# A change to a kernel

A Trainium2 kernel in Tile for eight cores. Each change is traced through the code before it is run; then its result is given, and at the end why.

## The inputs

From the reference program:

~~~python
kernel_name = 'mk_decoder_postln_d1_seqx_r8_0e14db'
~~~

The reference program's inputs, by name, type and shape, before any split over the cores:

~~~text
x: bfloat16 [32, 56, 128]
ctx_1024: bfloat16 [32, 1500, 128]
L0_attn_w_attn: bfloat16 [128, 384]
L0_attn_b_attn: bfloat16 [384]
L0_attn_w_proj: bfloat16 [128, 128]
L0_attn_b_proj: bfloat16 [128]
L0_xattn_wq: bfloat16 [128, 128]
L0_xattn_wk: bfloat16 [128, 128]
L0_xattn_wv: bfloat16 [128, 128]
L0_xattn_wo: bfloat16 [128, 128]
L0_xattn_rel_bias: bfloat16 [32, 16]
L0_ffn_w1_w: bfloat16 [512, 128]
L0_ffn_w1_s: bfloat16 [512]
L0_ffn_w2_w: bfloat16 [512, 128]
L0_ffn_w2_s: bfloat16 [512]
L0_ffn_h1_w: bfloat16 [512, 512]
L0_ffn_h1_s: bfloat16 [512]
L0_ffn_h2_w: bfloat16 [512, 512]
L0_ffn_h2_s: bfloat16 [512]
L0_ffn_w3_w: bfloat16 [128, 512]
L0_ffn_w3_s: bfloat16 [128]
~~~

## The kernel

This version passes the check below. Lines that stand in the diff are not repeated here, as marked.

~~~python
import ml_dtypes
import numpy as np
import concourse.bass as bass
# ... lines 4 to 21 stand in the diff
    if a < 8:
# ... lines 23 to 409 stand in the diff
~~~

## The check

Each version is built for the chip and then run in the instruction-level simulator with its race detector on. The run must end, and the outputs must be finite and agree with the reference within bounds. A version can fail by a data race, a semaphore race, a deadlock, NaN or inf, wrong values, a read of memory that it has not written, or a refusal by the build. The simulator fills memory that was never written with NaN and refuses most reads of bytes that still belong to an earlier tile. Tile gives a tile its slot at its first write; tiles of one tag take their slots in the order in which the code first writes them, while other ready work may be reordered; a deadlock over slots is found when the kernel is built.

## Change 1, to the kernel above

~~~diff
--- before.py
+++ after.py
@@ -4,18 +4,24 @@
 from concourse import mybir
 BF = mybir.dt.bfloat16
 F32 = mybir.dt.float32
+I32 = mybir.dt.int32
+ET = mybir.EngineType
 ACTF = mybir.ActivationFunctionType
 ALU = mybir.AluOpType
+AX = mybir.AxisListType
 NB, T, D, S, H = 4, 56, 128, 1500, 16
 NT, P = 12, 125
 EPS = 1e-5
 CORES = ("core_a", "core_b", "hbm")
-NEAR = 305
 def input_shard_spec():
-    return {
+    spec = {
         "x": (CORES, None, None),
         "ctx_1024": (CORES, None, None),
     }
+    for n in ("w1", "w2", "h1", "h2", "w3"):
+        spec[f"L0_ffn_{n}_w"] = (CORES, None)
+        spec[f"L0_ffn_{n}_s"] = (CORES,)
+    return spec
 def _bucket(rp):
     b = 16 if rp > 0 else 0
     a = abs(rp)
@@ -23,387 +29,552 @@
         return b + a
     return b + 7 + sum(a >= lim for lim in (8, 12, 16, 23, 32, 46, 64, 91))
 def _consts():
-    c = np.zeros((128, 256 + NEAR), np.float32)
+    c = np.zeros((128, 362), np.float32)
     c[:, 0:128] = np.eye(128)
     for t in range(112):
         for s in range(112):
             if t // 56 != s // 56 or s > t:
                 c[t, 128 + s] = -1e12
     for p in range(128):
-        c[p, 240 + p // 8] = 1.0
-    for d in range(NEAR):
-        c[_bucket(d - 55), 256 + d] += 1.0
-        c[31, 256 + d] -= 1.0
-    return c.astype(ml_dtypes.bfloat16)
+        c[p, 240 + (p % 64) // 8] = 1.0
+        c[p, 248 + (p // 8) % 2] = 1.0
+    for k in range(56):
+        c[k, 250 + 56 + k] = 1.0
+    o = np.zeros((128, 308), np.float32)
+    for i in range(4):
+        for col in range(308):
+            o[i * 32 + _bucket(col + 3 - i - 55), col] += 1.0
+            o[i * 32 + 31, col] -= 1.0
+    return c.astype(ml_dtypes.bfloat16), o.astype(ml_dtypes.bfloat16)
 def kernel(tc, ins, outs):
+    nc = tc.nc
+    c1, c2 = _consts()
+    cblob = nc.inline_tensor(c1, name="kconsts")
+    oblob = nc.inline_tensor(c2, name="konehot")
+    with (
+        tc.sbuf_pool(name="cst", bufs=1) as cp,
+        tc.sbuf_pool(name="wk", bufs=3) as wp,
+        tc.manual_schedule(engines={ET.PE, ET.Activation, ET.DVE}),
+    ):
+        _body(tc, ins, outs, cp, wp, cblob, oblob)
+def _body(tc, ins, outs, cp, wp, cblob, oblob):
     nc = tc.nc
     pe, act, dve, pool, sp = nc.tensor, nc.scalar, nc.vector, nc.gpsimd, nc.sync
     x, ctx = ins["x"], ins["ctx_1024"]
     out = outs[0]
-    cblob = nc.inline_tensor(_consts(), name="kconsts")
-    with (
-        tc.sbuf_pool(name="cst", bufs=1) as cp,
-        tc.sbuf_pool(name="wk", bufs=3) as wp,
-        tc.psum_pool(name="sc", bufs=2) as scp,
-        tc.psum_pool(name="ms", bufs=3) as msp,
-        tc.psum_pool(name="pv", bufs=1) as pvp,
-    ):
-        act.preload_act_table_set("natural_log_exp_and_others")
-        def big():
-            return scp.tile([128, 2, 512], F32, name="sc", tag="sc")
-        def misc(shape, dt=F32):
-            return msp.tile(shape, dt, name="ms", tag="ms")
-        def load(eng, shape, src, name, dt=BF):
-            t = cp.tile(shape, dt, name=name)
-            eng.dma_start(out=t[:], in_=src)
-            return t
-        xn = load(sp, [112, 2, 128], x[:, :, :].rearrange("(j i) t c -> (i t) j c", j=2), "xn")
-        cst = load(act, [128, 256 + NEAR], cblob[:, :], "cst")
-        wat = load(sp, [128, 384], ins["L0_attn_w_attn"][:, :], "wat")
-        wqx = load(act, [128, 128], ins["L0_xattn_wq"][:, :], "wqx")
-        wkx = load(sp, [128, 128], ins["L0_xattn_wk"][:, :], "wkx")
-        batt = load(pool, [128, 3], ins["L0_attn_b_attn"][:].rearrange("(k p) -> p k", p=128), "batt")
-        bprj = load(pool, [1, 128], ins["L0_attn_b_proj"][:].unsqueeze(0), "bprj")
-        wpj = load(act, [128, 128], ins["L0_attn_w_proj"][:, :], "wpj")
-        rel = load(pool, [32, 16], ins["L0_xattn_rel_bias"][:, :], "rel")
-        ident = cst[:, 0:128]
-        mask = cst[0:112, 128:240]
-        hmask = cst[:, 240:256]
-        oneh = cst[0:32, 256 : 256 + NEAR]
-        ctxn = [cp.tile([P, NT, 128], BF, name=f"ctxn{b}") for b in range(NB)]
-        ctxT = [cp.tile([128, NT, 128], BF, name=f"ctxT{b}") for b in range(NB)]
-        vaug = [cp.tile([128, NT, H, 9], BF, name=f"vaug{b}") for b in range(NB)]
-        def load_ctx(b, e1, e2):
-            e1.dma_start(out=ctxn[b][:, 0:2, :], in_=ctx[b, 0:250, :].rearrange("(j p) c -> p j c", p=P))
-            e2.dma_start(out=ctxn[b][:, 2:12, :], in_=ctx[b, 250:1500, :].rearrange("(p j) c -> p j c", p=P))
-        load_ctx(0, sp, act)
-        wvx = load(sp, [128, 128], ins["L0_xattn_wv"][:, :], "wvx")
-        load_ctx(1, sp, sp)
-        wox = cp.tile([64, 2, 128], BF, name="wox")
-        for par in range(2):
-            pool.dma_start(
-                out=wox[:, par, :],
-                in_=ins["L0_xattn_wo"][:, :].rearrange("(w q d) c -> q w d c", q=2, d=8)[par],
-            )
-        w1n = load(sp, [128, 4, 128], ins["L0_ffn_w1_w"][:, :].rearrange("(p m) i -> p m i", m=4), "w1n")
-        w2n = load(sp, [128, 4, 128], ins["L0_ffn_w2_w"][:, :].rearrange("(p m) i -> p m i", m=4), "w2n")
-        load_ctx(2, sp, sp)
-        h1n = load(sp, [128, 4, 512], ins["L0_ffn_h1_w"][:, :].rearrange("(p m) i -> p m i", m=4), "h1n")
-        h2n = load(sp, [128, 4, 512], ins["L0_ffn_h2_w"][:, :].rearrange("(p m) i -> p m i", m=4), "h2n")
-        w3n = load(sp, [128, 512], ins["L0_ffn_w3_w"][:, :], "w3n")
-        load_ctx(3, sp, sp)
-        scl = cp.tile([128, 4, 4], BF, name="scl")
-        for k, nm in enumerate(("w1", "w2", "h1", "h2")):
-            pool.dma_start(out=scl[:, k, :], in_=ins[f"L0_ffn_{nm}_s"][:].rearrange("(p m) -> p m", m=4))
-        s3 = load(pool, [128, 1], ins["L0_ffn_w3_s"][:].unsqueeze(1), "s3")
-        eps = cp.tile([128, 1], F32, name="eps")
-        pool.memset(eps[:], EPS)
-        ones1 = cp.tile([1, 112], BF, name="ones1")
-        pool.memset(ones1[:], 1.0)
-        battf = cp.tile([128, 3], F32, name="battf")
-        pool.tensor_copy(battf[:], batt[:])
-        for b in range(NB):
-            pool.memset(ctxT[b][:, :, P:128], 0.0)
-            pool.memset(vaug[b][:, :, :, 8:9], 1.0)
-        NW = 4
-        wts = [cp.tile([P, H, 64], BF, name=f"wt{i}") for i in range(NW)]
-        for i in range(NW):
-            pool.memset(wts[i][:, :, 56:64], 1.0)
-        def ln_rstd(ps, n):
-            st = wp.tile([112, 2, 6], F32, name="st", tag="st")
-            mv = wp.tile([112, 2, 2], F32, name="mv", tag="mv")
-            rs = wp.tile([112, 2], F32, name="rs", tag="rs")
-            for j in range(n):
-                dve.bn_stats(st[:, j, :], ps[j])
-                dve.bn_aggr(mv[:, j, :], st[:, j, :])
-            act.activation(rs[:, 0:n], mv[:, 0:n, 1], ACTF.Ln, bias=eps[0:112, :])
-            act.activation(rs[:, 0:n], rs[:, 0:n], ACTF.Exp, scale=-0.5)
-            return mv, rs
-        xTp = misc([128, 2, 112], BF)
-        for j in range(2):
-            pe.transpose(xTp[:, j, :], xn[:, j, :], ident[0:112, 0:112])
-        xT = cp.tile([128, 2, 112], BF, name="xT")
-        dve.tensor_copy(xT[:], xTp[:])
-        qk = big()
+    def sb(shape, name, dt=BF):
+        return cp.tile(shape, dt, name=name)
+    def load(eng, shape, src, name, dt=BF):
+        t = cp.tile(shape, dt, name=name)
+        eng.dma_start(out=t[:], in_=src)
+        return t
+    xn = load(sp, [112, 2, 128], x[:, :, :].rearrange("(j i) t c -> (i t) j c", j=2), "xn")
+    cst = load(act, [128, 362], cblob[:, :], "cst")
+    wat = load(sp, [128, 384], ins["L0_attn_w_attn"][:, :], "wat")
+    batt = load(act, [128, 3], ins["L0_attn_b_attn"][:].rearrange("(k p) -> p k", p=128), "batt")
+    wpj = load(sp, [128, 128], ins["L0_attn_w_proj"][:, :], "wpj")
+    oneh = load(act, [128, 308], oblob[:, :], "oneh")
+    act.preload_act_table_set("natural_log_exp_and_others")
+    bprj = load(pool, [1, 128], ins["L0_attn_b_proj"][:].unsqueeze(0), "bprj")
+    ident = cst[:, 0:128]
+    id112 = cst[0:112, 0:112]
+    mask = cst[0:112, 128:240]
+    m8 = cst[:, 240:248]
+    mpar = cst[:, 248:250]
+    shid = cst[0:56, 250:362]
+    ctxn = [sb([P, NT, 128], f"ctxn{b}") for b in range(NB)]
+    ctxT = [sb([128, NT * P + 4], f"ctxT{b}") for b in range(NB)]
+    kT = [sb([128, NT * P + 4], f"kT{b}") for b in range(NB)]
+    vaug = [sb([128, NT, 8, 17], f"vaug{b}") for b in range(NB)]
+    qbd = [sb([128, 8, 56], f"qbd{b}") for b in range(NB)]
+    def load_ctx(b):
+        sp.dma_start(out=ctxn[b][:, 0:2, :], in_=ctx[b, 0:250, :].rearrange("(j p) c -> p j c", p=P))
+        sp.dma_start(out=ctxn[b][:, 2:12, :], in_=ctx[b, 250:1500, :].rearrange("(p j) c -> p j c", p=P))
+    rel4 = sb([128, 64], "rel4")
+    dve.memset(rel4[:], 0.0)
+    load_ctx(0)
+    wkx = load(sp, [128, 128], ins["L0_xattn_wk"][:, :], "wkx")
+    wqx = load(sp, [128, 128], ins["L0_xattn_wq"][:, :], "wqx")
+    for i in range(4):
+        pool.dma_start(out=rel4[32 * i : 32 * i + 32, 16 * i : 16 * i + 16], in_=ins["L0_xattn_rel_bias"][:, :])
+    load_ctx(1)
+    wvx = load(sp, [128, 128], ins["L0_xattn_wv"][:, :], "wvx")
+    won = load(sp, [128, 128], ins["L0_xattn_wo"][:, :], "won")
+    w1n = load(sp, [64, 128], ins["L0_ffn_w1_w"][:, :], "w1n")
+    w2n = load(sp, [64, 128], ins["L0_ffn_w2_w"][:, :], "w2n")
+    h1n = load(sp, [64, 512], ins["L0_ffn_h1_w"][:, :], "h1n")
+    h2n = load(sp, [64, 512], ins["L0_ffn_h2_w"][:, :], "h2n")
+    w3n = load(sp, [16, 512], ins["L0_ffn_w3_w"][:, :], "w3n")
+    load_ctx(2)
+    load_ctx(3)
+    scl = sb([64, 5], "scl")
+    for k, nm in enumerate(("w1", "w2", "h1", "h2", "w3")):
+        n = 16 if nm == "w3" else 64
+        pool.dma_start(out=scl[0:n, k : k + 1], in_=ins[f"L0_ffn_{nm}_s"][:].unsqueeze(1))
+    eps = sb([128, 1], "eps", F32)
+    dve.memset(eps[:], EPS)
+    ones1 = sb([1, 112], "ones1")
+    dve.memset(ones1[:], 1.0)
+    NW = 20
+    wts = [sb([P, H, 64], f"wt{i}") for i in range(NW)]
+    for b in range(NB):
+        pool.memset(ctxT[b][:, NT * P :], 0.0)
+        pool.memset(kT[b][:, NT * P :], 0.0)
+    for b in range(NB):
+        pool.memset(vaug[b][:, :, :, 16:17], 1.0)
+    for i in range(NW):
+        pool.memset(wts[i][:, :, 56:64], 1.0)
+    sclf = sb([64, 5], "sclf", F32)
+    pool.tensor_copy(sclf[:, 0:4], scl[:, 0:4])
+    pool.tensor_copy(sclf[0:16, 4:5], scl[0:16, 4:5])
+    for k, w in enumerate((w1n, w2n, h1n, h2n, w3n)):
+        n = 16 if k == 4 else 64
+        pool.tensor_scalar(w[:], w[:], sclf[0:n, k : k + 1], 1.0, ALU.mult, ALU.mult)
+    wom = sb([128, 2, 128], "wom")
+    mparf = sb([128, 2], "mparf", F32)
+    pool.tensor_copy(mparf[:], mpar)
+    for par in range(2):
+        pool.tensor_scalar(wom[:, par, :], won[:], mparf[:, par : par + 1], 1.0, ALU.mult, ALU.mult)
+    def wt(shape, name, dt=F32):
+        return wp.tile(shape, dt, name=name, tag=name)
+    def newton(var, n):
+        v, y, a = wt([112, 1], "nv")[0:n], wt([112, 1], "ny")[0:n], wt([112, 1], "na")[0:n]
+        dve.tensor_scalar(v, var, EPS, None, ALU.add)
+        dve.tensor_scalar(y.bitcast(I32), v.bitcast(I32), -0.5, float(0x5F3759DF), ALU.mult, ALU.add)
+        for _ in range(2):
+            dve.tensor_tensor(a, y, y, ALU.mult)
+            dve.scalar_tensor_tensor(a, a, -0.5, v, ALU.mult, ALU.mult)
+            dve.scalar_tensor_tensor(y, a, 1.5, y, ALU.add, ALU.mult)
+        return y
+    def newton_pool(var, n, mean):
+        v, y, a = wt([112, 1], "pv_")[0:n], wt([112, 1], "py_")[0:n], wt([112, 1], "pa_")[0:n]
+        pool.tensor_scalar(v, var, EPS, 1.0, ALU.add, ALU.mult)
+        pool.tensor_scalar(y.bitcast(I32), v.bitcast(I32), -0.5, float(0x5F3759DF), ALU.mult, ALU.add)
+        for _ in range(2):
+            pool.tensor_tensor(a, y, y, ALU.mult)
+            pool.tensor_tensor(a, a, v, ALU.mult)
+            pool.tensor_scalar(a, a, -0.5, 1.5, ALU.mult, ALU.add)
+            pool.tensor_tensor(y, y, a, ALU.mult)
+        return y
+    def ln_act(var, n):
+        r = wt([112, 1], "lr")[0:n]
+        act.activation(r, var, ACTF.Ln, bias=eps[0:n, :])
+        act.activation(r, r, ACTF.Exp, scale=-0.5)
+        return r
+    def stats(src, n):
+        st, mv = wt([112, 6], "st"), wt([112, 2], "mv")
+        dve.bn_stats(st[0:n], src)
+        dve.bn_aggr(mv[0:n], st[0:n])
+        return mv
+    chp = tc.psum_pool(name="ch", bufs=4)
+    flp = tc.psum_pool(name="fl", bufs=4)
+    ch_pool, fl_pool = chp.__enter__(), flp.__enter__()
+    def ch(shape, dt=F32):
+        return ch_pool.tile(shape, dt, name="ch", tag="ch")
+    def fl(shape, dt=F32):
+        return fl_pool.tile(shape, dt, name="fl", tag="fl")
+    x1 = sb([112, 2, 128], "x1")
+    x1T = sb([128, 2, 112], "x1T")
+    xT = sb([128, 2, 112], "xT")
+    rsd = 1.0 / float(np.sqrt(np.float32(128)))
+    battf = sb([128, 3], "battf", F32)
+    xb = sb([112, 2, 128], "xb", F32)
+    vp = sb([112, 2, 128], "vp")
+    wvp = sb([128, 128], "wvp")
+    wvT = sb([128, 128], "wvT")
+    bvb = sb([128, 112], "bvb")
+    eb = sb([P, 2, H, 56], "eb")
+    qTs = [sb([128, 112], f"qTs{j}") for j in range(2)]
+    kTs = [sb([128, 112], f"kTs{j}") for j in range(2)]
+    def x_transpose(j):
+        tp = ch([128, 112], BF)
+        pe.transpose(tp[:], xn[:, j, :], id112)
+        dve.tensor_copy(xT[:, j, :], tp[:])
+    def attn_qk(j, on_act):
+        qk = ch([128, 2, 112])
         for k in range(2):
-            pe.matmul(qk[:, k, 0:224], lhsT=wat[:, k * 128 : (k + 1) * 128], rhs=xT[:], start=True, stop=True)
-        qT = cp.tile([128, 224], BF, name="qTs")
-        kT = cp.tile([128, 224], BF, name="kTs")
-        dve.tensor_scalar(qT[:], qk[:, 0, 0:224], battf[:, 0:1], None, ALU.add)
-        act.activation(kT[:], qk[:, 1, 0:224], ACTF.Identity, bias=battf[:, 1:2])
-        vps = misc([112, 2, 128])
-        for j in range(2):
-            pe.matmul(vps[:, j, :], lhsT=xT[:, j, :], rhs=wat[:, 256:384], start=True, stop=True)
-        vs = cp.tile([112, 2, 128], BF, name="vs")
-        act.copy(vs[:], vps[:])
-        sps = misc([112, 2, 112])
-        for j in range(2):
-            pe.matmul(sps[:, j, :], lhsT=ident[0:112, 0:112], rhs=mask, start=True, stop=False)
-            pe.matmul(sps[:, j, :], lhsT=qT[:, j * 112 : (j + 1) * 112], rhs=kT[:, j * 112 : (j + 1) * 112], start=False, stop=True)
-        mx = cp.tile([112, 2], F32, name="mx")
-        dve.reduce_max(mx[:], sps[:], axis=mybir.AxisListType.X)
-        nmx = cp.tile([112, 2], F32, name="nmx")
-        rsd = 1.0 / float(np.sqrt(np.float32(128)))
-        dve.tensor_scalar(nmx[:], mx[:], -rsd, None, ALU.mult)
-        pex = cp.tile([112, 2, 112], F32, name="pex")
-        sm = cp.tile([112, 2], F32, name="sm")
-        for j in range(2):
-            act.activation(pex[:, j, :], sps[:, j, :], ACTF.Exp, bias=nmx[:, j : j + 1], scale=rsd, accum_out=sm[:, j : j + 1])
-        rsm = cp.tile([112, 2], F32, name="rsm")
-        dve.reciprocal(rsm[:], sm[:])
-        pn = cp.tile([112, 2, 112], BF, name="pn")
-        for j in range(2):
-            dve.tensor_scalar(pn[:, j, :], pex[:, j, :], rsm[:, j : j + 1], None, ALU.mult)
-        pTp = misc([112, 2, 112], BF)
-        for j in range(2):
-            pe.transpose(pTp[:, j, :], pn[:, j, :], ident[0:112, 0:112])
-        pT = cp.tile([112, 2, 112], BF, name="pT")
-        dve.tensor_copy(pT[:], pTp[:])
-        avp = misc([128, 2, 112])
-        for j in range(2):
-            pe.matmul(avp[:, j, :], lhsT=vs[:, j, :], rhs=pT[:, j, :], start=True, stop=True)
-        avT = cp.tile([128, 2, 112], BF, name="avT")
-        dve.tensor_scalar(avT[:], avp[:], battf[:, 2:3], None, ALU.add)
-        y1 = misc([112, 2, 128])
-        for j in range(2):
-            pe.matmul(y1[:, j, :], lhsT=ones1[:], rhs=bprj[:], start=True, stop=False)
-            pe.matmul(y1[:, j, :], lhsT=ident[0:112, 0:112], rhs=xn[:, j, :], start=False, stop=False)
-            pe.matmul(y1[:, j, :], lhsT=avT[:, j, :], rhs=wpj[:], start=False, stop=True)
-        mv, rs = ln_rstd([y1[:, 0, :], y1[:, 1, :]], 2)
-        x1 = cp.tile([112, 2, 128], BF, name="x1")
-        for j in range(2):
-            dve.tensor_scalar(x1[:, j, :], y1[:, j, :], mv[:, j, 0:1], rs[:, j : j + 1], ALU.subtract, ALU.mult)
-        x1Tp = misc([128, 2, 112], BF)
-        for j in range(2):
-            pe.transpose(x1Tp[:, j, :], x1[:, j, :], ident[0:112, 0:112])
-        x1T = cp.tile([128, 224], BF, name="x1T")
-        dve.tensor_copy(x1T[:], x1Tp[:].rearrange("p j t -> p (j t)"))
-        wTp = misc([128, 2, 128], BF)
-        pe.transpose(wTp[:, 0, :], wqx[:], ident)
-        pe.transpose(wTp[:, 1, :], wkx[:], ident)
-        wT = cp.tile([128, 2, 128], BF, name="wT")
-        act.copy(wT[:], wTp[:])
-        wkbd = cp.tile([128, H, 128], BF, name="wkbd")
+            pe.matmul(qk[:, k, :], lhsT=wat[:, k * 128 : k * 128 + 128], rhs=xT[:, j, :], start=True, stop=True)
+        if on_act:
+            act.activation(kTs[j][:], qk[:, 1, :], ACTF.Identity, bias=battf[:, 1:2])
+        dve.tensor_scalar(qTs[j][:], qk[:, 0, :], battf[:, 0:1], rsd, ALU.add, ALU.mult)
+        if not on_act:
+            dve.tensor_scalar(kTs[j][:], qk[:, 1, :], battf[:, 1:2], None, ALU.add)
+    nm = [sb([112, 1], f"nm{j}", F32) for j in range(2)]
+    sm = [sb([112, 1], f"sm{j}", F32) for j in range(2)]
+    rs = [sb([112, 1], f"rs{j}", F32) for j in range(2)]
+    pex = [sb([112, 112], f"pex{j}") for j in range(2)]
+    yv = [sb([112, 128], f"yv{j}", F32) for j in range(2)]
+    def attn_soft(j, mk):
+        sps = mk([112, 112])
+        pe.matmul(sps[:], lhsT=id112, rhs=mask, start=True, stop=False)
+        pe.matmul(sps[:], lhsT=qTs[j][:], rhs=kTs[j][:], start=False, stop=True)
+        dve.tensor_reduce(nm[j][:], sps[:], AX.X, ALU.max, negate=True)
+        return sps
+    def attn_exp(j, sps):
+        act.activation(pex[j][:], sps[:], ACTF.Exp, bias=nm[j][:], accum_out=sm[j][:])
+    def attn_pT(j, mk):
+        tp = mk([112, 112], BF)
+        pe.transpose(tp[:], pex[j][:], id112)
+        dve.reciprocal(rs[j][:], sm[j][:])
+        pT = sb([112, 112], f"pT{j}")
+        dve.tensor_copy(pT[:], tp[:])
+        return pT
+    def attn_av(j, mk, pT):
+        ps = mk([112, 128])
+        pe.matmul(ps[:], lhsT=pT[:], rhs=vp[:, j, :], start=True, stop=True)
+        dve.scalar_tensor_tensor(yv[j][:], ps[:], rs[j][:], xb[:, j, :], ALU.mult, ALU.add)
+        return stats(yv[j][:], 112)
+    def attn_x1(j, mk, mv, r):
+        dve.tensor_scalar(x1[:, j, :], yv[j][:], mv[:, 0:1], r, ALU.subtract, ALU.mult)
+        tp = mk([128, 112], BF)
+        pe.transpose(tp[:], x1[:, j, :], id112)
+        dve.tensor_copy(x1T[:, j, :], tp[:])
+    def ctx_tr(mk, b, r):
+        n = 8 if r == 0 else 4
+        tp = mk([128, 8, 128], BF)
+        for i in range(n):
+            pe.transpose(tp[:, i, 0:P], ctxn[b][:, r * 8 + i, :], ident[0:P, 0:P])
+        dve.tensor_copy(
+            ctxT[b][:, r * 8 * P : (r * 8 + n) * P].rearrange("p (i s) -> p i s", s=P), tp[:, 0:n, 0:P]
+        )
+    def k_proj(mk, b, r, e):
+        ps = mk([128, 512])
+        pe.matmul(ps[:, 0:500], lhsT=wkx[:], rhs=ctxT[b][:, r * 500 : r * 500 + 500], start=True, stop=True)
+        e(kT[b][:, r * 500 : r * 500 + 500], ps[:, 0:500])
+    def v_proj(mk, b, r):
+        ps = mk([128, 4, 128])
+        for i in range(4):
+            o = (r * 4 + i) * P
+            pe.matmul(ps[:, i, :], lhsT=ctxT[b][:, o : o + 128], rhs=wvx[:], start=True, stop=True)
+        dve.tensor_copy(vaug[b][:, r * 4 : r * 4 + 4, :, 0:16], ps[:].rearrange("p i (w e) -> p i w e", e=16))
+    def q_proj(mk, b):
+        ps = mk([128, 56])
+        pe.matmul(ps[:], lhsT=wqx[:], rhs=x1T[:, b // 2, (b % 2) * 56 : (b % 2) * 56 + 56], start=True, stop=True)
         dve.tensor_tensor(
-            wkbd[:],
-            wT[:, 1, :].unsqueeze(1).to_broadcast([128, H, 128]),
-            hmask.unsqueeze(2).to_broadcast([128, H, 128]),
+            qbd[b][:],
+            ps[:].unsqueeze(1).to_broadcast([128, 8, 56]),
+            m8.unsqueeze(2).to_broadcast([128, 8, 56]),
             ALU.mult,
         )
-        mh = cp.tile([128, H, 128], BF, name="mh")
+    def near_bias(j, g):
+        bp = fl([128, 7, 64])
+        for u in range(7):
+            base = 52 - 4 * (g * 7 + u) + P * j
+            pe.matmul(bp[:, u, :], lhsT=oneh[:, base : base + 128], rhs=rel4[:], start=True, stop=True)
+        act.activation(
+            eb[:, j, :, g * 28 : g * 28 + 28],
+            bp[0:P].rearrange("p u (i h) -> p h (u i)", h=H),
+            ACTF.Exp,
+        )
+    x_transpose(0)
+    dve.tensor_copy(battf[:], batt[:])
+    attn_qk(0, True)
+    tp = fl([128, 128], BF)
+    pe.transpose(tp[:], wat[:, 256:384], ident)
+    act.copy(wvT[:], tp[:])
+    sps = attn_soft(0, ch)
+    dve.tensor_copy(bvb[:], batt[:, 2:3].to_broadcast([128, 112]))
+    x_transpose(1)
+    ps = fl([128, 128])
+    pe.matmul(ps[:], lhsT=wvT[:], rhs=wpj[:], start=True, stop=True)
+    act.copy(wvp[:], ps[:])
+    attn_exp(0, sps)
+    ps = fl([112, 2, 128])
+    for j in range(2):
+        pe.matmul(ps[:, j, :], lhsT=xT[:, j, :], rhs=wvp[:], start=True, stop=True)
+    act.copy(vp[:], ps[:])
+    pT = attn_pT(0, ch)
+    xp = fl([112, 2, 128])
+    for j in range(2):
+        pe.matmul(xp[:, j, :], lhsT=id112, rhs=xn[:, j, :], start=True, stop=False)
+        pe.matmul(xp[:, j, :], lhsT=bvb[:], rhs=wpj[:], start=False, stop=False)
+        pe.matmul(xp[:, j, :], lhsT=ones1[:], rhs=bprj[:], start=False, stop=True)
+    act.copy(xb[:], xp[:])
+    mv = attn_av(0, ch, pT)
+    near_bias(0, 0)
+    r = ln_act(mv[:, 1:2], 112)
+    ctx_tr(fl, 0, 0)
+    ctx_tr(fl, 0, 1)
+    k_proj(fl, 0, 0, act.copy)
+    attn_x1(0, ch, mv, r)
+    q_proj(ch, 0)
+    k_proj(fl, 0, 1, act.copy)
+    k_proj(fl, 0, 2, dve.tensor_copy)
+    near_bias(0, 1)
+    attn_qk(1, False)
+    near_bias(1, 0)
+    near_bias(1, 1)
+    flp.__exit__(None, None, None)
+    chp.__exit__(None, None, None)
+    mspm = tc.psum_pool(name="ms", bufs=2, reuse_waits="tile")
+    scpm = tc.psum_pool(name="sc", bufs=3, reuse_waits="tile")
+    msp, scp = mspm.__enter__(), scpm.__enter__()
+    def ms(shape, dt=F32):
+        return msp.tile(shape, dt, name="ms", tag="ms")
+    wmine = sb([128, 704], "wmine")
+    wall = sb([128, 8, 704], "wall")
+    def ffn_weights():
+        tp = ms([128, 704], BF)
+        pe.transpose(tp[:, 0:64], w1n[:], ident[0:64, 0:64])
+        pe.transpose(tp[:, 64:128], w2n[:], ident[0:64, 0:64])
+        for q, w in enumerate((h1n, h2n)):
+            for k in range(4):
+                o = 128 + q * 256 + k * 64
+                pe.transpose(tp[:, o : o + 64], w[:, k * 128 : k * 128 + 128], ident[0:64, 0:64])
+        for k in range(4):
+            o = 640 + k * 16
+            pe.transpose(tp[:, o : o + 16], w3n[:, k * 128 : k * 128 + 128], ident[0:16, 0:16])
+        dve.tensor_copy(wmine[:], tp[:])
+        with tc.collective(replica_groups=[list(range(8))], shared_outs=[wall[:]], sems=1) as cc:
+            cc.remote_dma_broadcast_einops(wall[:], wmine[:], remote_sem=cc.sems[0], repeat="R p f -> S p R f")
+            cc.wait_inc(cc.sems[0], 16, acquire=[wall[:]])
+    def W12(k, m):
+        return wall[:, 2 * m : 2 * m + 2, k * 64 : k * 64 + 64]
+    def HW(q, k, m):
+        o = 128 + q * 256 + k * 64
+        return wall[:, 2 * m : 2 * m + 2, o : o + 64]
+    def W3(k):
+        o = 640 + k * 16
+        return wall[:, :, o : o + 16]
+    aT = sb([128, 2, 2, 56], "aT")
+    aTu = sb([128, 2, 2, 56], "aTu")
+    x2U = [sb([112, 128], "x2U0"), sb([56, 128], "x2U1"), sb([56, 128], "x2U2")]
+    x2T = [sb([128, 112], "x2T0"), sb([128, 56], "x2T1"), sb([128, 56], "x2T2")]
+    recs = sb([128, NB, 8], "recs", F32)
+    pvt = {}
+    def fin_norm(b):
+        o = pvt.pop(b)
+        an = sb([128, 8, 16], f"an{b}")
+        dve.reciprocal(recs[:, b, :], o[:, :, 16])
+        dve.tensor_tensor(an[:], o[:, :, 0:16], recs[:, b, :].unsqueeze(2).to_broadcast([128, 8, 16]), ALU.mult)
+        return an
+    def fin_tr(b, mk, an):
+        tp = mk([128, 2, 64], BF)
+        pe.transpose(tp[:].rearrange("p q t -> p (q t)"), an[:].rearrange("p w d -> p (w d)"), ident)
+        dst = aTu[:, :, b, :] if b < 2 else aT[:, b - 2, :, :]
+        dve.tensor_copy(dst, tp[:, :, 0:56])
+    def finish(b, mk):
+        fin_tr(b, mk, fin_norm(b))
+    def unit_mm(u, mk):
+        n = 112 if u == 0 else 56
+        y2 = mk([n, 128])
+        pe.matmul(
+            y2[:],
+            lhsT=id112 if u == 0 else ident[0:112, 56 * (u - 1) : 56 * (u - 1) + 56],
+            rhs=x1[:, 0 if u == 0 else 1, :],
+            start=True,
+            stop=False,
+        )
+        for par in range(2):
+            lhsT = aTu[:, par].rearrange("p b t -> p (b t)") if u == 0 else aT[:, u - 1, par, :]
+            pe.matmul(y2[:], lhsT=lhsT, rhs=wom[:, par, :], start=False, stop=(par == 1))
+        return y2
+    def unit_tr(u, mk):
+        n = 112 if u == 0 else 56
+        tp = mk([128, n], BF)
+        pe.transpose(tp[:], x2U[u][:], ident[0:n, 0:n])
+        dve.tensor_copy(x2T[u][:], tp[:])
+    ustate = {}
+    def unit_a(u):
+        n = 112 if u == 0 else 56
+        y2 = unit_mm(u, ms)
+        y2s = sb([n, 128], f"y2s{u}", F32)
+        dve.tensor_copy(y2s[:], y2[:])
+        mv = stats(y2s[:], n)
+        ustate[u] = (y2s, mv, newton_pool(mv[0:n, 1:2], n, None))
+    def unit_b(u):
+        n = 112 if u == 0 else 56
+        y2s, mv, r = ustate[u]
+        dve.tensor_scalar(x2U[u][:], y2s[:], mv[0:n, 0:1], r, ALU.subtract, ALU.mult)
+        unit_tr(u, ms)
+    hA1 = sb([128, 4, 112], "hA1")
+    hp1 = sb([128, 4, 112], "hp1", F32)
+    def early_w12(m):
+        ps = ms([128, 2, 112])
+        for k in range(2):
+            pe.matmul(ps[:, k, :], lhsT=W12(k, m), rhs=x2T[0][:], start=True, stop=True)
+        e = wt([128, 112], "e")
+        act.activation(e[:], ps[:, 0, :], ACTF.Exp, scale=-1.0)
+        dve.tensor_scalar(e[:], e[:], 1.0, None, ALU.add)
+        dve.reciprocal(e[:], e[:])
+        dve.tensor_tensor(e[:], e[:], ps[:, 0, :], ALU.mult)
+        dve.tensor_tensor(hA1[:, m, :], e[:], ps[:, 1, :], ALU.mult)
+    def early_h1(m2):
+        ps = ms([128, 2, 112])
+        for mm in range(2):
+            for k in range(4):
+                pe.matmul(ps[:, mm, :], lhsT=HW(0, k, m2 * 2 + mm), rhs=hA1[:, k, :], start=(k == 0), stop=(k == 3))
+        dve.tensor_copy(hp1[:, 2 * m2 : 2 * m2 + 2, :], ps[:])
+    def scores(g):
+        b, i = divmod(g, NT)
+        ps = scp.tile([128, 2, 512], F32, name="sc", tag="sc")
         for q in range(2):
-            mp = big()
-            for i in range(2):
-                pe.matmul(mp[:, i, :], lhsT=wT[:, 0, :], rhs=wkbd[:, q * 8 + i * 4 : q * 8 + i * 4 + 4, :], start=True, stop=True)
-            act.copy(mh[:, q * 8 : q * 8 + 8, :].rearrange("p h c -> p (h c)"), mp[:].rearrange("p i f -> p (i f)"))
-        eb = cp.tile([P, 2, H, 56], BF, name="eb")
-        for j in range(2):
-            bp = big()
-            for t in range(56):
-                pe.matmul(
-                    bp[0:P, t // 28, (t % 28) * 16 : (t % 28) * 16 + 16],
-                    lhsT=oneh[:, 55 - t + j * P : 55 - t + j * P + P],
-                    rhs=rel[:],
-                    start=(t % 28 == 0),
-                    stop=(t % 28 == 27),
-                    skip_group_check=True,
-                )
-            for i in range(2):
-                act.activation(
-                    eb[:, j, :, i * 28 : i * 28 + 28],
-                    bp[0:P, i, 0:448].rearrange("p (t h) -> p h t", h=H),
-                    ACTF.Exp,
-                )
-        def ctx_transpose(b, r):
-            tp = misc([128, 6, 128], BF)
-            for i in range(6):
-                pe.transpose(tp[:, i, 0:P], ctxn[b][:, r * 6 + i, :], ident[0:P, 0:P])
-            dve.tensor_copy(ctxT[b][:, r * 6 : r * 6 + 6, 0:P], tp[:, :, 0:P])
-        def v_proj(b, r):
-            vp = misc([128, 4, 128])
-            for i in range(4):
-                pe.matmul(vp[:, i, :], lhsT=ctxT[b][:, r * 4 + i, :], rhs=wvx[:], start=True, stop=True)
-            dve.tensor_copy(
-                vaug[b][:, r * 4 : r * 4 + 4, :, 0:8],
-                vp[:].rearrange("p i (h d) -> p i h d", d=8),
+            pe.matmul(
+                ps[:, q, 0:448],
+                lhsT=kT[b][64 * q : 64 * q + 64, i * P : i * P + 128],
+                rhs=qbd[b][64 * q : 64 * q + 64].rearrange("p h t -> p (h t)"),
+                start=True,
+                stop=True,
             )
-        qf = [cp.tile([128, H, 56], BF, name=f"qf{b}") for b in range(NB)]
-        def queries(b, e0, e1):
-            qp = big()
-            for h in range(H):
-                pe.matmul(
-                    qp[:, h // 8, (h % 8) * 56 : (h % 8) * 56 + 56],
-                    lhsT=mh[:, h, :],
-                    rhs=x1T[:, b * 56 : b * 56 + 56],
-                    start=True,
-                    stop=True,
-                )
-            for i, e in ((0, e0), (1, e1)):
-                (e.copy if e is act else e.tensor_copy)(
-                    qf[b][:, i * 8 : i * 8 + 8, :].rearrange("p h t -> p (h t)"), qp[:, i, 0:448]
-                )
-        for r in range(2):
-            ctx_transpose(0, r)
-        for r in range(3):
-            v_proj(0, r)
-        queries(0, dve, act)
-        w1T = cp.tile([128, 4, 128], BF, name="w1T")
-        w2T = cp.tile([128, 4, 128], BF, name="w2T")
-        h1T = cp.tile([128, 4, 4, 128], BF, name="h1T")
-        h2T = cp.tile([128, 4, 4, 128], BF, name="h2T")
-        w3T = cp.tile([128, 4, 128], BF, name="w3T")
-        sclf = cp.tile([128, 4, 4], F32, name="sclf")
-        s3f = cp.tile([128, 1], F32, name="s3f")
-        pool.tensor_copy(sclf[:], scl[:])
-        pool.tensor_copy(s3f[:], s3[:])
-        for k, w in enumerate((w1n, w2n, h1n, h2n)):
+        w = wts[g % NW]
+        act.activation(
+            w[:, :, 0:56].rearrange("p (q h) t -> p q h t", q=2),
+            ps[0:P, :, 0:448].rearrange("p q (h t) -> p q h t", t=56),
+            ACTF.Exp,
+        )
+        if i < 2:
+            dve.tensor_tensor(w[:, :, 0:56], w[:, :, 0:56], eb[:, i], ALU.mult)
+    def pv(g):
+        b, i = divmod(g, NT)
+        if i == 0:
+            pvt[b] = ms([128, 8, 17])
+        w = wts[g % NW]
+        for k in range(8):
+            pe.matmul(
+                pvt[b][:, k, :],
+                lhsT=w[:, 2 * k : 2 * k + 2, :].rearrange("p h t -> p (h t)"),
+                rhs=vaug[b][0:P, i, k, :],
+                start=(i == 0 and k == 0),
+                stop=(i == NT - 1),
+                skip_group_check=True,
+            )
+    st = {}
+    def X3():
+        st["s"] = attn_soft(1, ms)
+        attn_exp(1, st["s"])
+    def X5():
+        st["pT"] = attn_pT(1, ms)
+    def X6():
+        st["mv"] = attn_av(1, ms, st["pT"])
+        st["r"] = newton_pool(st["mv"][:, 1:2], 112, None)
+    def X7():
+        attn_x1(1, ms, st["mv"], st["r"])
+    def PVs(b, a, c):
+        return [lambda g=b * NT + i: pv(g) for i in range(a, c)]
+    def Tj(b):
+        return [lambda r=r: ctx_tr(ms, b, r) for r in range(2)]
+    def Kj(b):
+        return [lambda r=r: k_proj(ms, b, r, dve.tensor_copy) for r in range(3)]
+    def Vj(b):
+        return [lambda r=r: v_proj(ms, b, r) for r in range(3)]
+    Qj = [lambda b=b: q_proj(ms, b) for b in range(NB)]
+    T1, T2, T3 = Tj(1), Tj(2), Tj(3)
+    K1, K2, K3 = Kj(1), Kj(2), Kj(3)
+    V0, V1, V2, V3 = Vj(0), Vj(1), Vj(2), Vj(3)
+    plan = [
+        [T1[0], T1[1]],
+        [K1[0], Qj[1]],
+        [K1[1], X3],
+        [K1[2], X5],
+        [X6, V0[0]],
+        [V0[1], V0[2]],
+        PVs(0, 0, 4) + [T2[0]],
+        PVs(0, 4, 8) + [X7, T2[1]],
+        PVs(0, 8, 12) + [K2[0], lambda: finish(0, ms)],
+        [Qj[2], K2[1]],
+        [K2[2], V1[0]],
+        [V1[1], V1[2]],
+        PVs(1, 0, 4) + [ffn_weights],
+        PVs(1, 4, 8) + [T3[0], T3[1]],
+        PVs(1, 8, 12) + [K3[0], lambda: finish(1, ms)],
+        [Qj[3], K3[1], lambda: unit_a(0)],
+        [K3[2], V2[0]],
+        [V2[1], V2[2], lambda: unit_b(0)],
+        PVs(2, 0, 4) + [lambda: early_w12(0)],
+        PVs(2, 4, 8) + [lambda: early_w12(1), lambda: early_w12(2)],
+        PVs(2, 8, 12) + [lambda: early_w12(3), lambda: finish(2, ms)],
+        [V3[0], lambda: unit_a(1), V3[1], V3[2]] + PVs(3, 0, 4),
+        PVs(3, 4, 8) + [lambda: early_h1(0), lambda: unit_b(1)],
+        PVs(3, 8, 10) + [lambda: early_h1(1)],
+    ]
+    for k, jobs in enumerate(plan):
+        scores(2 * k)
+        scores(2 * k + 1)
+        for f in jobs:
+            f()
+    act.preload_act_table_set("gelu_and_others")
+    for f in PVs(3, 10, 12):
+        f()
+    an3 = fin_norm(3)
+    scpm.__exit__(None, None, None)
+    mspm.__exit__(None, None, None)
+    tlp = tc.psum_pool(name="tl", bufs=8, reuse_waits="tile")
+    tl_pool = tlp.__enter__()
+    def tl(shape, dt=F32):
+        return tl_pool.tile(shape, dt, name="tl", tag="tl")
+    hB1 = sb([128, 4, 112], "hB1")
+    hC = [sb([128, 4, 112], f"hC{j}") for j in range(2)]
+    def w12(u):
+        uv = [tl([128, 4, 56]) for _ in range(2)]
+        for k in range(2):
             for m in range(4):
-                pool.tensor_scalar(w[:, m, :], w[:, m, :], sclf[:, k, m : m + 1], 0.5 if k == 1 else 1.0, ALU.mult, ALU.mult)
-        pool.tensor_scalar(w3n[:], w3n[:], s3f[:], 1.0, ALU.mult, ALU.mult)
-        def wtrans(dst, srcs):
-            tp = misc([128, 4, 128], BF)
-            for i, s in enumerate(srcs):
-                pe.transpose(tp[:, i, :], s, ident)
-            dve.tensor_copy(dst, tp[:])
-        ffn_jobs = [
-            lambda: wtrans(w1T[:], [w1n[:, m, :] for m in range(4)]),
-            lambda: wtrans(w2T[:], [w2n[:, m, :] for m in range(4)]),
-        ]
-        for wn, wT_ in ((h1n, h1T), (h2n, h2T)):
+                pe.matmul(uv[k][:, m, :], lhsT=W12(k, m), rhs=x2T[u][:], start=True, stop=True)
+        th = sb([128, 4, 56], f"th{u}", F32)
+        act.activation(th[:], uv[0][:], ACTF.Tanh, scale=0.5)
+        return uv, th
+    def silu(u, uv, th):
+        h = sb([128, 4, 56], f"hA_{u}")
+        dve.scalar_tensor_tensor(th[:], th[:], 1.0, uv[0][:], ALU.add, ALU.mult)
+        dve.scalar_tensor_tensor(h[:], th[:], 0.5, uv[1][:], ALU.mult, ALU.mult)
+        return h
+    def hid(q, src, n):
+        ps = tl([128, 4, n])
+        for m in range(4):
             for k in range(4):
-                ffn_jobs.append(lambda wn=wn, wT_=wT_, k=k: wtrans(wT_[:, k], [wn[:, m, k::4] for m in range(4)]))
-        ffn_jobs.append(lambda: wtrans(w3T[:], [w3n[:, k::4] for k in range(4)]))
-        aT = cp.tile([64, 2, 2, 2, 56], BF, name="aT")
-        x2 = cp.tile([112, 2, 128], BF, name="x2")
-        x2T = cp.tile([128, 2, 112], BF, name="x2T")
-        pvt = {}
-        def finish(b):
-            o = pvt.pop(b)
-            rec = wp.tile([128, 8], F32, name="rec", tag="rec")
-            an = wp.tile([128, 8, 8], BF, name="an", tag="an")
-            for par in range(2):
-                sl = slice(par * 64, par * 64 + 64)
-                dve.reciprocal(rec[sl, :], o[sl, :, par * 9 + 8])
-                dve.tensor_tensor(
-                    an[sl], o[sl, :, par * 9 : par * 9 + 8], rec[sl, :].unsqueeze(2).to_broadcast([64, 8, 8]), ALU.mult
-                )
-            tp = misc([64, 2, 64], BF)
-            pe.transpose(tp[:].rearrange("p q t -> p (q t)"), an[:].rearrange("p w d -> p (w d)"), ident)
-            dve.tensor_copy(aT[:, :, b // 2, b % 2, :], tp[:, :, 0:56])
-        def pair_tail(j):
-            y2 = misc([112, 128])
-            pe.matmul(y2[:], lhsT=ident[0:112, 0:112], rhs=x1[:, j, :], start=True, stop=False)
-            for par in range(2):
-                pe.matmul(
-                    y2[:],
-                    lhsT=aT[:, par, j].rearrange("p b t -> p (b t)"),
-                    rhs=wox[:, par, :],
-                    start=False,
-                    stop=(par == 1),
-                )
-            mv, rs = ln_rstd([y2[:]], 1)
-            dve.tensor_scalar(x2[:, j, :], y2[:], mv[:, 0, 0:1], rs[:, 0:1], ALU.subtract, ALU.mult)
-            tp = misc([128, 112], BF)
-            pe.transpose(tp[:], x2[:, j, :], ident[0:112, 0:112])
-            dve.tensor_copy(x2T[:, j, :], tp[:])
-        def scores(g):
-            b, i = divmod(g, NT)
-            ps = big()
-            for q in range(2):
-                pe.matmul(
-                    ps[:, q, 0:448],
-                    lhsT=ctxT[b][:, i, :],
-                    rhs=qf[b][:, q * 8 : q * 8 + 8, :].rearrange("p h t -> p (h t)"),
-                    start=True,
-                    stop=True,
-                )
-            w = wts[g % NW]
-            act.activation(
-                w[:, :, 0:56].rearrange("p (q h) t -> p q h t", q=2),
-                ps[0:P, :, 0:448].rearrange("p q (h t) -> p q h t", t=56),
-                ACTF.Exp,
-            )
-            if i < 2:
-                dve.tensor_tensor(w[:, :, 0:56], w[:, :, 0:56], eb[:, i], ALU.mult)
-        def pv(g):
-            b, i = divmod(g, NT)
-            if i == 0:
-                pvt[b] = pvp.tile([128, 8, 18], F32, name="pv", tag="pv")
-            w = wts[g % NW]
-            for k in range(8):
-                pe.matmul(
-                    pvt[b][:, k, :],
-                    lhsT=w[:, 2 * k : 2 * k + 2, :].rearrange("p h t -> p (h t)"),
-                    rhs=vaug[b][0:P, i, 2 * k : 2 * k + 2, :].rearrange("p h d -> p (h d)"),
-                    start=(i == 0 and k == 0),
-                    stop=(i == NT - 1),
-                    skip_group_check=True,
-                )
-            if i == NT - 1:
-                finish(b)
-                if b % 2 == 1:
-                    pair_tail(b // 2)
-        LAG = 2
-        for g in range(NB * NT + LAG):
-            if g < NB * NT:
-                scores(g)
-                b, i = divmod(g, NT)
-                if b + 1 < NB:
-                    if i in (0, 2):
-                        ctx_transpose(b + 1, i // 2)
-                    elif i in (4, 6, 8):
-                        v_proj(b + 1, (i - 4) // 2)
-                    elif i == 1:
-                        queries(b + 1, dve, dve)
-                if i in (3, 5, 7, 9) and ffn_jobs:
-                    ffn_jobs.pop(0)()
-            if g >= LAG:
-                pv(g - LAG)
-        act.preload_act_table_set("gelu_and_others")
-        x2Tf = x2T[:].rearrange("p j t -> p (j t)")
-        hA = cp.tile([128, 4, 224], BF, name="hA")
-        hB = cp.tile([128, 4, 224], BF, name="hB")
-        hC = cp.tile([128, 4, 224], BF, name="hC")
-        u, v = big(), big()
-        for q in range(2):
-            for ps, w in ((u, w1T), (v, w2T)):
-                for m in range(2):
-                    pe.matmul(ps[:, q, m * 224 : m * 224 + 224], lhsT=w[:, q * 2 + m, :], rhs=x2Tf, start=True, stop=True)
-            th = wp.tile([128, 448], F32, name="th", tag="th")
-            act.activation(th[:], u[:, q, 0:448], ACTF.Tanh, scale=0.5)
-            dve.scalar_tensor_tensor(th[:], th[:], 1.0, u[:, q, 0:448], ALU.add, ALU.mult)
-            dve.tensor_tensor(hA[:, q * 2 : q * 2 + 2, :].rearrange("p m t -> p (m t)"), th[:], v[:, q, 0:448], ALU.mult)
-        for src, dst, w in ((hA, hB, h1T), (hB, hC, h2T)):
-            ps = big()
-            for m in range(4):
-                for k in range(4):
-                    pe.matmul(
-                        ps[:, m // 2, (m % 2) * 224 : (m % 2) * 224 + 224],
-                        lhsT=w[:, k, m, :],
-                        rhs=src[:, k, :],
-                        start=(k == 0),
-                        stop=(k == 3),
-                    )
-            for q in range(2):
-                act.activation(dst[:, q * 2 : q * 2 + 2, :].rearrange("p m t -> p (m t)"), ps[:, q, 0:448], ACTF.Gelu)
-        act.preload_act_table_set("natural_log_exp_and_others")
-        y3 = misc([112, 2, 128])
-        for j in range(2):
-            pe.matmul(y3[:, j, :], lhsT=ident[0:112, 0:112], rhs=x2[:, j, :], start=True, stop=False)
-            for k in range(4):
-                pe.matmul(y3[:, j, :], lhsT=hC[:, k, j * 112 : j * 112 + 112], rhs=w3T[:, k, :], start=False, stop=(k == 3))
-        mv, rs = ln_rstd([y3[:, 0, :], y3[:, 1, :]], 2)
-        fin = cp.tile([112, 2, 128], BF, name="fin")
-        every = cp.tile([112, 8, 2, 128], BF, name="every")
-        for j in range(2):
-            dve.tensor_scalar(fin[:, j, :], y3[:, j, :], mv[:, j, 0:1], rs[:, j : j + 1], ALU.subtract, ALU.mult)
-        finf = fin[:].rearrange("p j c -> p (j c)")
-        evf = every[:].rearrange("p r j c -> p r (j c)")
-        with tc.collective(replica_groups=[list(range(8))], shared_outs=[evf], sems=1) as cc:
-            (recv,) = cc.sems
-            cc.remote_dma_broadcast_einops(evf, finf, remote_sem=recv, repeat="R p f -> S p R f")
-            cc.wait_inc(recv, 16, acquire=[evf])
-        sp.dma_start(
-            out=out[:, :, :].rearrange("(r j i) t c -> (i t) (r j) c", j=2, i=2),
-            in_=every[:].rearrange("p r j c -> p (r j) c"),
-        )
+                pe.matmul(ps[:, m, :], lhsT=HW(q, k, m), rhs=src[:, k, :], start=(k == 0), stop=(k == 3))
+        return ps
+    def w3_out(j):
+        y3 = tl([112, 128])
+        if j == 0:
+            pe.matmul(y3[:], lhsT=id112, rhs=x2U[0][:], start=True, stop=False)
+        else:
+            pe.matmul(y3[:], lhsT=ident[0:56, 0:112], rhs=x2U[1][:], start=True, stop=False)
+            pe.matmul(y3[:], lhsT=shid, rhs=x2U[2][:], start=False, stop=False)
+        for k in range(4):
+            pe.matmul(y3[:], lhsT=hC[j][:, k, :], rhs=W3(k), start=False, stop=(k == 3))
+        return y3
+    uv1, th1 = w12(1)
+    act.activation(hB1[:], hp1[:], ACTF.Gelu)
+    fin_tr(3, tl, an3)
+    y2 = unit_mm(2, tl)
+    hA_1 = silu(1, uv1, th1)
+    mv2 = stats(y2[:], 56)
+    r2 = newton(mv2[0:56, 1:2], 56)
+    ps = hid(1, hB1, 112)
+    act.activation(hC[0][:], ps[:], ACTF.Gelu)
+    ps = hid(0, hA_1, 56)
+    hB_1 = sb([128, 4, 56], "hB_1")
+    act.activation(hB_1[:], ps[:], ACTF.Gelu)
+    dve.tensor_scalar(x2U[2][:], y2[:], mv2[0:56, 0:1], r2, ALU.subtract, ALU.mult)
+    unit_tr(2, tl)
+    uv2, th2 = w12(2)
+    y3 = w3_out(0)
+    y3s = sb([112, 128], "y3s", F32)
+    dve.tensor_copy(y3s[:], y3[:])
+    mv3 = stats(y3s[:], 112)
+    r3 = newton_pool(mv3[:, 1:2], 112, None)
+    hA_2 = silu(2, uv2, th2)
+    ps = hid(1, hB_1, 56)
+    act.activation(hC[1][:, :, 0:56], ps[:], ACTF.Gelu)
+    fin = [sb([112, 128], f"fin{j}") for j in range(2)]
+    every = [sb([112, 8, 128], f"every{j}") for j in range(2)]
+    outv = out[:, :, :].rearrange("(r j i) t c -> j (i t) r c", j=2, i=2)
+    ps = hid(0, hA_2, 56)
+    hB_2 = sb([128, 4, 56], "hB_2")
+    act.activation(hB_2[:], ps[:], ACTF.Gelu)
+    ps = hid(1, hB_2, 56)
+    act.activation(hC[1][:, :, 56:112], ps[:], ACTF.Gelu)
+    act.preload_act_table_set("natural_log_exp_and_others")
+    with tc.collective(replica_groups=[list(range(8))], shared_outs=[e[:] for e in every], sems=2) as cc:
+        dve.tensor_scalar(fin[0][:], y3s[:], mv3[:, 0:1], r3, ALU.subtract, ALU.mult)
+        cc.remote_dma_broadcast_einops(every[0][:], fin[0][:], remote_sem=cc.sems[0], repeat="R p f -> S p R f")
+        cc.wait_inc(cc.sems[0], 16, acquire=[every[0][:]])
+        sp.dma_start(out=outv[0], in_=every[0][:])
+        y3 = w3_out(1)
+        mv = stats(y3[:], 112)
+        r = ln_act(mv[:, 1:2], 112)
+        dve.tensor_scalar(fin[1][:], y3[:], mv[:, 0:1], r, ALU.subtract, ALU.mult)
+        cc.remote_dma_broadcast_einops(every[1][:], fin[1][:], remote_sem=cc.sems[1], repeat="R p f -> S p R f")
+        cc.wait_inc(cc.sems[1], 16, acquire=[every[1][:]])
+        sp.dma_start(out=outv[1], in_=every[1][:])
+    tlp.__exit__(None, None, None)
~~~

### Trace

1. The diff, in order.
- Imports and constants: `I32`, `ET` and `AX` are added. The shard spec gains the five FFN weights and scales. `cst` becomes [128,362], and a second constant blob is [128,308].
- Scheduling: `tc.manual_schedule` covers PE, Activation and DVE.
- Projections: K is projected explicitly (`kT`, `qbd`, `m8`). `vaug` becomes [128,12,8,17], and `wom` replaces `wox`.
- **Self-attention**: Wv·Wproj is folded, exp is unnormalised, and the second pair's rsqrt is done by Newton steps on Pool.
- PSUM: pools `ch`4+`fl`4, then `ms`2+`sc`3×2, then `tl`8.
- `wts` grows to 20, a `plan` list orders the jobs, a collective fills `wall`, and a second collective has two semaphores.

2. Constants. `mask` is 128:240, `m8` 240:248, `mpar` 248:250 and `shid` 250:362. The loop sets `c[k, 306+k]`, so `shid[k, 56+k]=1`. The largest column is 361, inside 362. For `oneh`, `base = 52-4U+125j` is 0 at its lowest (j=0, U=13). At its highest it is 177, ending at 305 of 308. Row block i encodes distance `col+3-i-55`, which is s-(4U+i)+125j. That matches t=4U+i, and `rel4` is zeroed and then filled block-diagonally. The indices fit.

3. Does the folded self-attention keep its value? q carries `rsd`, and the -1e12 mask is added unscaled, so masked terms still vanish. `wvT` is [v,c] and `wvp` is Wv·Wp. `xb` adds x, bv·Wp and bproj. `yv = ps*rs + xb`, with `rs` the reciprocal of the fp32 `accum_out`. The value is the same up to bf16 rounding.

4. Cross-attention scores. For q=1, partitions 64..127 hold heads 8..15, and `(p % 64)//8` selects the head within the half. `kT[..., i*P : i*P+128]` ends at 1375+128=1503 for i=11, and the tile is 1504 wide with 1500:1504 zeroed. Tile i=3 reads columns 500..502, which belong to the next `k_proj`. For b=1, `K1[2]` is at step 3 and scores 12 at step 6. For b=2, step 10 precedes step 12, and for b=3, step 16 precedes step 18. No column is read unwritten.

5. The two K=64 matmuls use different row tiles and may overlap. Could they meet in one bank? The Trainium skill's PSUM page says writes from different row tiles into one bank collide. Here `ps[:, q, 0:448]` is 1792 B into separate 2 KiB rows of `[128,2,512]`, so each q has its own bank. The other partial-K matmuls (125, 112, 56, 64, 16, 1) all start at row 0, so their row groups overlap rather than running beside each other.

6. Is a `wts` slot overwritten before its `pv`? With NW=20, scores(20..23) are at steps 10-11 and pv(0..3) at step 6. Scores(32) is at 16 and pv(12) at 12; scores(40) is at 20 and pv(20) at 14; scores(44) is at 22 and pv(24) at 18. In the other direction, pv(32..35) at step 20 follows scores(35) at 17. Pv(44,45) at step 23 follows scores at 22, and the last two come after the loop. Both directions hold.

7. V and its users. V0 ends at step 5 with PV at 6; V1 ends at 11 with PV at 12; V2 ends at 17 with PV at 18. V3 is listed before `PVs(3,0,4)` in step 21. `vaug` has 128 partitions, equal to its PSUM source, and column 16 is set to one. Output rows of parity par keep only their own 8 dims through `wom`, since p=16w+d has parity `(p//8)%2`. The PV group starts with one `start` at k=0, and later slices find bits clear and overwrite. The result is right per head.

8. Deadlock over slots with fixed order? `ms` has two. `pvt[b]` holds one for three steps, and every other job takes one tile and reads it before the next is allocated. In `finish`, `fin_norm` is the last reader of `pvt`, and then `fin_tr` takes a tile. At step 21 `pvt[2]` is gone, and V3 and `unit_a(1)` precede `pvt[3]`. For `tl`, the ninth tile (second of `uv2`) needs an early one back; `silu(1, ...)` and `fin_tr` have already consumed `uv1` and tile 3. In the first phase, `sps` is read by `attn_exp` before four more `ch` tiles are taken. No cycle shows.

9. PSUM sizes: 4+4, 2+6 and 8 banks. `ch`/`fl` tiles reach 2048 B (`[128,8,128]` bf16), the FFN transpose is 1408 B, and `hid` is 1792 B. The 125-wide transpose is odd; its padding half-word lands in column 125 of its own 128-wide slot, which is not read. SBUF: `wts` 40 KiB, ctx, K and V about 48 KiB, `wall` 11 KiB, the rest small, far below 208 KiB.

10. FFN weights. Core R owns rows 64R..64R+63. `wall[:, 2m:2m+2, ...]` is therefore hidden chunk m, and w3 gives 8×16=128 outputs. Offsets run 0, 64, 128..639, 640..703. The scale is per row, and `scl[16:64,4]` is never read because `sclf` copies the parts separately. `early_w12` at step 18 follows the collective at step 12 and `unit_b(0)` at 17. A two-free-dim `lhsT` stays on partitions in dim 0, so its form is hardware-legal.

11. Second collective: are waits crossed? Each core sends `fin[0]` before waiting on `sems[0]`, and `fin[1]` has its own `sems[1]`. The data sent depends on local work plus the earlier completed exchange. Each output DMA reads an acquired `every[j]`. No wait is shared by two broadcasts.

12. Engines and memory. Pool reads only `mv`, `sclf`, weights and other SBUF tiles, never PSUM. Each DVE two-tensor op has at most one PSUM input (`e` with `ps`, `th` with `uv`). ACT and DVE both read the `qk` bank, on printed tile accesses that the framework's bank tracker serialises. The Newton seed goes through fp32 on integer bits; rounding of tens of units is harmless, and two iterations bring it well below bf16 error.

13. Tail. `unit_mm` takes identity columns 0:56 and 56:112 for units 1 and 2, matching `aT[:, b-2]`. `w3_out(1)` places unit 2 through `shid`. Tanh and Gelu follow the gelu preload, and Ln/Exp follow the last one. `hp1` is complete at step 23. Rotating `mv` tiles never exceed three live.

14. Forecast: no fault was found. The riskiest new access is the rotating `wts` with delayed `pv`, closed by `PVs(0, 0, 4)` at step 6 against scores(20) at step 10. Residual risk lies in the builder's acceptance of the int32 bitcasts and the 3-D stationary operand.

Verdict before the run: it passes the check (chance of passing: 77 in 100).

### Result

The version was refused by the build.

~~~text
AssertionError: matmul: the stationary operand (lhsT) lowers to [[5632, 128], [704, 2], [1, 64]], which must be a [K, M] pattern with exactly one free dimension (got 3 dims including the partition dim); slice or rearrange lhsT so its free dims merge (the compiler back end: "RHS AP can only have one free dimension")
~~~

## Trying a fix

The build refuses a stationary operand with two free dimensions. In the message, 5632 = 8 × 704 is the row of `wall`, `[704, 2]` is the pair of core blocks `2 * m : 2 * m + 2`, and `[1, 64]` is one 64-column run. `W12` returns that slice, first used as `lhsT` in `early_w12(0)`. The two runs lie 704 elements apart, so they cannot merge. `HW` has the same shape and the same fault. Both arise from the change's per-core layout of `wall`; step 10 called this form legal. The repair here puts the 2 × 64 weights of each chunk side by side. One local copy into chunk-major order does so for every user and leaves the broadcast unchanged. `W3` is a moving operand, outside this message; the other printed `lhsT` slices merge.

~~~diff
--- before.py
+++ after.py
@@ -314,4 +314,5 @@
     wmine = sb([128, 704], "wmine")
     wall = sb([128, 8, 704], "wall")
+    wch = sb([128, 10, 8, 64], "wch")
     def ffn_weights():
         tp = ms([128, 704], BF)
@@ -329,9 +330,10 @@
             cc.remote_dma_broadcast_einops(wall[:], wmine[:], remote_sem=cc.sems[0], repeat="R p f -> S p R f")
             cc.wait_inc(cc.sems[0], 16, acquire=[wall[:]])
+    def pack_weights():
+        dve.tensor_copy(wch[:], wall[:, :, 0:640].rearrange("p r (c e) -> p c r e", e=64))
     def W12(k, m):
-        return wall[:, 2 * m : 2 * m + 2, k * 64 : k * 64 + 64]
+        return wch[:, k, 2 * m : 2 * m + 2, :].rearrange("p r e -> p (r e)")
     def HW(q, k, m):
-        o = 128 + q * 256 + k * 64
-        return wall[:, 2 * m : 2 * m + 2, o : o + 64]
+        return wch[:, 2 + q * 4 + k, 2 * m : 2 * m + 2, :].rearrange("p r e -> p (r e)")
     def W3(k):
         o = 640 + k * 16
@@ -481,5 +483,5 @@
         [K3[2], V2[0]],
         [V2[1], V2[2], lambda: unit_b(0)],
-        PVs(2, 0, 4) + [lambda: early_w12(0)],
+        PVs(2, 0, 4) + [pack_weights, lambda: early_w12(0)],
         PVs(2, 4, 8) + [lambda: early_w12(1), lambda: early_w12(2)],
         PVs(2, 8, 12) + [lambda: early_w12(3), lambda: finish(2, ms)],
~~~

Each `W12` and `HW` slice becomes 128 adjacent columns of `wch`, one free dimension. `wch` adds 10 × 8 × 64 × 2 = 10240 bytes per partition. DVE waits in `pack_weights` for the exchange, whose sends come from step 12 and depend on no later work, so no cycle arises. The index 2 + 4q + k reproduces the old offset 128 + 256q + 64k. What weighs against it is the tail, which the refused build had not reached, and the strided `W3`. Chance of passing: 77 in 100.

The patched version produced NaN or inf.

~~~text
concourse.bass_interp.WorkerFailure: Worker process crashed during simulation: 1 (exit code 1), 3 (exit code 1), 4 (exit code 1), 5 (exit code 1), 6 (exit code 1), 7 (exit code 1), 8 (exit code 1)
Worker 1 raised bass_rust.NonfiniteError: dt.float32@ms_1040_set:[[224, 128], [1, 112]]_acted has 120 nonfinite elements, 0.8370535714285714%
(The other workers' errors are in this exception's `raised`, and on stderr.)
~~~

### A second try, on top of the first

The first fault is gone: the build accepts the packed operands, and the run now shows a second fault that the refusal hid. The message names an fp32 `ms` tile of row 224 = 2 × 112, its first 112 columns, after an activation. That is `ps[:, 0, :]` in `early_w12`, the only printed activation reading this shape from an `ms` tile. 120 of 128 × 112 = 14336 elements is the printed 0.837%; 120 fills no whole row of 112 or column of 128, so scattered overflow is likely, not unwritten memory. `Exp` with `scale=-1.0` passes fp32's largest value once u is below about -88.7. The change brought in this form; the former `Tanh` was bounded. The repair here bounds the argument: at -80, exp(80) is about 5.5e34, its reciprocal stays normal, and SiLU there is practically zero. `silu` in the tail keeps `Tanh`.

~~~diff
--- before.py
+++ after.py
@@ -397,5 +397,6 @@
             pe.matmul(ps[:, k, :], lhsT=W12(k, m), rhs=x2T[0][:], start=True, stop=True)
         e = wt([128, 112], "e")
-        act.activation(e[:], ps[:, 0, :], ACTF.Exp, scale=-1.0)
+        dve.tensor_scalar(e[:], ps[:, 0, :], -80.0, None, ALU.max)
+        act.activation(e[:], e[:], ACTF.Exp, scale=-1.0)
         dve.tensor_scalar(e[:], e[:], 1.0, None, ALU.add)
         dve.reciprocal(e[:], e[:])
~~~

With u held at -80 or above, the exponential, the sum with 1.0 and the reciprocal are all finite, and the later product uses the unclamped u. `e` passes from DVE to Activation and back in program order, which forms no cycle, and no space is added. The remaining risk is the tail, the second collective and the accuracy bounds, or that the large u came from wrong data. Chance of passing: 77 in 100.

The patched version passed the check.

The pass confirms both patches for the check: the packed operands build, and the clamp cures the overflow, with outputs within bounds; the patched version was not run on a chip. "120 fills no whole row of 112" is false: 120 exceeds 112 and is only no multiple of it. Given up are 10240 bytes per partition, one DVE copy in `pack_weights`, a DVE step before the Activation exponential in each `early_w12`, and the exact value of SiLU below -80.

## Why change 1 failed

Two rules decide the case. The message gives the first: without DoubleRow, a stationary operand has one free dimension once its free dims merge, so two contiguous runs may stand in it only if the outer step equals the run's length. Before the change each core held whole transposed weights, and slices such as `w[:, q * 2 + m, :]` of `w1T` and `w2T` were single runs of 128. `W3(k)` also keeps two free dims, but it is used as `rhs`, and it passed.

The second rule belongs to the sigmoid form: an intermediate must be finite even where the final value is harmless. `1 / (1 + exp(-u))` tends to zero for very negative u, but the exponential itself overflows first, and the simulator refuses it at that instruction. `Tanh` with `scale=0.5`, which stood there before, stays bounded for every finite u.

On a chip. The build refuses this version, so no program exists and nothing reaches a chip.

On a chip. The build refuses this version, so no program exists and nothing reaches a chip.

The trace in hindsight. Step 10 went wrong: "A two-free-dim `lhsT` stays on partitions in dim 0, so its form is hardware-legal." It tested only where the partitions come from and never wrote out the steps. The other multi-dim `lhsT` operands merge: `w[:, 2 * k : 2 * k + 2, :]` on a `[P, H, 64]` tile steps 64 over runs of 64, and `aTu[:, par]` steps 56 over runs of 56. Both spell the merge with `.rearrange`; `W12` and `HW` do not, and that contrast was printed.

Step 14 did name "the 3-D stationary operand" as a residual risk, yet left it untested. Its other named risk, the int32 bitcasts, stands in the patched version and was accepted there.

The trace checked the order of `early_w12` and its PSUM inputs but not the range of its `Exp`. Step 3 compared values for self-attention; the same comparison of the new SiLU form with the bounded `Tanh` it replaced was not made. Step 8 has one false detail that did no harm: `pvt[3]` is held from step 21 past the loop to `fin_norm(3)`, longer than three steps. The counts in steps 2 and 6 hold when redone.

To carry over. When a change uses a slice with several free dims as lhsT, as here across the ranks of a gathered tile, write out the slice's steps and confirm that the free dims merge into one; an operand used only as rhs, as `W3` is here, passed with two. When it replaces a bounded function by an exponential, check the range of the argument, and bound it where it can overflow.
